# A change to a kernel

A Trainium2 kernel in raw Bass. Each change is traced through the code before it is run; then its result is given, and at the end why.

## The inputs

From the reference program:

~~~python
kernel_name = 'mk_lm_tower_d2_tok_ids768_r4_0ce7c9'
~~~

The reference program's inputs, by name, type and shape:

~~~text
x: int32 [4, 1024]
L0_tok_weight: float32 [192, 50257]
L0_attn_W_qkv: float32 [12, 16, 48]
L0_attn_b_qkv: float32 [12, 48]
L0_attn_W_out: float32 [192, 192]
L0_attn_b_out: float32 [192]
L0_ffn_router_w: float32 [192, 8]
L0_ffn_router_b: float32 [8]
L0_ffn_w1: float32 [8, 192, 512]
L0_ffn_w2: float32 [8, 192, 512]
L0_ffn_w3: float32 [8, 512, 192]
L1_attn_w_qkv: float32 [576, 192]
L1_attn_b_qkv: float32 [576]
L1_attn_w_proj: float32 [192, 192]
L1_attn_b_proj: float32 [192]
L1_attn_projection: float32 [64, 16]
L1_ffn_w_router: float32 [8, 192]
L1_ffn_expert_bias: float32 [8]
L1_ffn_Wg: float32 [8, 384, 192]
L1_ffn_Wu: float32 [8, 384, 192]
L1_ffn_Wd: float32 [8, 192, 384]
L1_ffn_sg: float32 [384, 192]
L1_ffn_su: float32 [384, 192]
L1_ffn_sd: float32 [192, 384]
~~~

## The kernel

This version passes the check below. Parts that the changes do not touch are left out, as marked.

~~~python
from contextlib import ExitStack, contextmanager
import numpy as np
import concourse.bass as bass
from concourse import mybir
F32 = mybir.dt.float32
BF16 = mybir.dt.bfloat16
I32 = mybir.dt.int32
U32 = mybir.dt.uint32
ALU = mybir.AluOpType
ACT = mybir.ActivationFunctionType
AX = mybir.AxisListType
P = 128
D = 192
DB = D - P
B, S = 4, 1024
T = B * S
NT = T // P
CT = 4
CHUNK = CT * P
TB = S // P
H, HD = 12, 16
GH = 4
NG = H // GH
GD = GH * HD
E = 8
EPS = 1e-5
SCALE0 = float(D) ** -0.5
PARTS = 3
Q_STACK = (0, 0, 1, 1, 0, 2)
K_STACK = (0, 1, 0, 1, 2, 0)
SK = len(Q_STACK) * HD
# ... lines 32 to 39 stand in the diff
    taken = []
    def new_sem(name, start=START):
        taken.append(nc.alloc_semaphore(name))
        if start:
            nc.sync.sem_inc(taken[-1], start)
        return taken[-1]
    yield new_sem
    nc.clear_and_free_semaphores(taken)
    nc.all_engine_barrier()
class Chain:
    def __init__(self, eng, sem, per_turn=0, turn=0):
        self.eng, self.sem, self.base, self.n, self.per_turn = eng, sem, turn * per_turn, 0, per_turn
    def __call__(self, ins):
        self.n += 1
        ins.then_inc(self.sem, 1)
        self.eng.wait_ge(self.sem, START + self.base + self.n)
def sems(new_sem, names):
    return {n: new_sem(n) for n in names.split()}
def layer_norm_stats(nc, dve, link, tiles, stats, mv, var_eps, var_ready):
    dve.nop(nofuse=True)
    for j, tile in enumerate(tiles):
        last = nc.vector.bn_stats(stats[:, j, :], tile)
    link(last)
    dve.nop(nofuse=True)
    for j in range(len(tiles)):
        last = nc.vector.bn_aggr(mv[:, j, :], stats[:, j, :])
    link(last)
    nc.vector.tensor_scalar(var_eps, mv[:, :, 1], EPS, None, ALU.add).then_inc(var_ready, 1)
# ... lines 68 to 74 left out
        last = nc.vector.tensor_scalar(normed[:, j, :], tile, mv[:, j, 0:1], tmp[:, j:j + 1],
                                       ALU.subtract, ALU.mult)
    return last
def pipeline(eng, turns, start, step, finish):
    start()
    step((0, 0), None, (1, 0))
    with eng.Fori(0, turns - 1) as i:
        step((1, i), (0, i), (0, i + 1))
        step((0, i + 1), (1, i), (1, i + 1))
    step((1, turns - 1), (0, turns - 1), None)
    finish()
def load_stacks(eng, s, b, g):
    for which, (stack, order) in enumerate(((s.q_stack, Q_STACK), (s.k_stack, K_STACK))):
        for k, part in enumerate(order):
            src = s.qk_parts[which, part, bass.ds(b * D + g * GD, GD), :]
            eng.dma_start(stack[k * HD:(k + 1) * HD, g, :, :],
                          src.rearrange("(s r) t -> r s t", r=HD)).then_inc(s.loaded[g], 16)
def embed_and_project(nc, a, s):
    with ExitStack() as ctx:
        new_sem = ctx.enter_context(semaphores(nc))
        def sb(name, shape, dt=F32):
            return ctx.enter_context(nc.sbuf_tensor("ep_" + name, shape, dt))
        h, v_nat, ps = s.h, s.v_nat, s.psum
        ids = sb("ids", [P, NT], I32)
        w_a = sb("w_a", [P, 2, P])
        w_b = sb("w_b", [DB, P])
        wv_a = sb("wv_a", [P, D])
        wv_b = sb("wv_b", [DB + 1, D])
        bias = sb("bias", [P, 3])
# ... lines 104 to 115 left out
        two = {n: [new_sem(f"ep_{n}{u}") for u in range(2)] for n in
               ("var", "std", "xn", "xt_ps", "xt", "v_ps", "high", "middle", "low", "sent")}
# ... lines 118 to 122 left out
        def _(pool):
# ... lines 124 to 129 left out
            for chunk in range(-GATHERED_AHEAD, NT // CT):
                for t in range((chunk + GATHERED_AHEAD) * CT, min((chunk + GATHERED_AHEAD + 1) * CT, NT)):
                    if t >= TB:
                        pool.wait_ge(gathered[t % TB], 16 * (t // TB))
                    pool.indirect_dma_start(out=h[:, t, :], out_offset=None, in_=a["table"],
                                            in_offset=bass.IndirectOffsetOnAxis(ap=ids[:, t:t + 1], axis=0)
# ... lines 136 to 160 left out
        def _(dve):
            nc.vector.memset(xt_b[DB:DB + 1, :, :], 1.0).then_inc(m["ep_ones"], 1)
            def tiles_of(u, k):
                return [h[:, k * TB + (u * CT + j), :] for j in range(CT)]
            def chain(u, k):
# ... lines 166 to 186 left out
            def step(this, prev, nxt):
# ... lines 188 to 203 left out
        def _(act):
# ... lines 205 to 217 left out
            def step(this, prev, nxt):
                u, k = this
                for r in range(3):
# ... lines 221 to 224 left out
                    nc.scalar.activation(parts[:, u, r, 0, :], ps[:, PS_QK + r, :], ACT.Identity,
                                         bias=bias[:, r:r + 1]).then_inc(two["high"][u], 1)
# ... lines 227 to 230 left out
            def finish():
                for u in range(2):
                    act.wait_ge(two["sent"][u], START + 64)
                load_stacks(act, s, 0, 0)
            pipeline(act, B, start, step, finish)
        @block.tensor
        def _(pe):
# ... lines 238 to 240 left out
            def transpose(u, k, prev):
                pe.wait_ge(two["xn"][u], START + k + 1)
                if prev:
                    pe.wait_ge(two["xt"][prev[0]], START + 2 * (prev[1] + 1))
# ... lines 245 to 248 left out
            def step(this, prev, nxt):
                u, k = this
                pe.wait_ge(two["xt"][u], START + 2 * (k + 1))
                for r in range(3):
                    if prev:
                        pe.wait_ge(two["high"][prev[0]], START + 3 * prev[1] + r + 1)
# ... lines 255 to 270 left out
def softmax_attention(nc, s):
    with ExitStack() as ctx:
        new_sem = ctx.enter_context(semaphores(nc))
        def sb(name, shape, dt=F32):
            return ctx.enter_context(nc.sbuf_tensor("sa_" + name, shape, dt))
        ps, v_nat, attn = s.psum, s.v_nat, s.attn
# ... lines 277 to 282 left out
        qst, kst, loaded = s.q_stack, s.k_stack, s.loaded
# ... lines 284 to 290 left out
        max_dram = nc.dram_tensor("max_rows_dram", [NG, GH * TB, P], BF16, kind="Internal").ap()
        def per_group(name):
            return [new_sem(f"sa_{name}{g}") for g in range(NG)]
        max_stored, max_loaded, v_ready = map(per_group, ("max_stored", "max_loaded", "v_ready"))
        scores_done, exp_done, pv_done, max_done = map(per_group, ("scores_done", "exp_done", "pv_done", "max_done"))
# ... lines 296 to 303 stand in the diff
        nc.all_engine_barrier()
        block = ctx.enter_context(nc.Block())
        def max_units(g, first, last):
            return [("max", g, k // (2 * TB), k // 2 % TB, k % 2) for k in range(first, last)]
        UNITS = GH * TB * 2
        AHEAD = 5
        PER = UNITS // STEPS
        before = max_units(0, 0, UNITS) + [("rows", 0, 0), ("rows", 0, 1)] + max_units(1, 0, AHEAD * PER)
# ... lines 312 to 334 left out
        place = {last: {u: n for n, u in enumerate(order(last))} for last in (False, True)}
# ... lines 336 to 347 left out
        def _(sp):
            for g in range(1, NG):
                load_stacks(sp, s, 0, g)
# ... lines 351 to 360 stand in the diff
                        n1, b1 = ((g + 1) % NG, b + (g + 1) // NG)
                        for half in range(2):
                            r, k = uses(b, place[last][("rows", n1, half)])
                            sp.wait_ge(ring_free[r], START + k + 1)
                            sp.nop(nofuse=True)
                        load_max(sp, n1, b1)
                    if not last:
# ... lines 368 to 374 stand in the diff
            pool.wait_ge(v_init, START + 1)
            nc.gpsimd.memset(v_ext[:, :, :, :, HD:HD + 1], 1.0).then_inc(v_init, 1)
            pool.wait_ge(v_init, START + 2)
            nc.gpsimd.memset(kst[SK:SK + 1, :, :, :], 1.0).then_inc(ones_row, 1)
            pool.wait_ge(ones_row, START + 1)
            with pool.Fori(0, B) as b:
# ... lines 381 to 386 left out
        def _(dve):
            def consume(b, n, unit, r, k):
# ... lines 389 to 395 left out
                elif kind == "rows":
                    nc.vector.tensor_scalar(max_rows[:, g, unit[2], :], slot[0:HD, 0:P], -1.0, None,
                                            ALU.mult).then_inc(ring_free[r], 1)
                else:
# ... lines 400 to 403 left out
                    dst = attn[:, bass.ds(b * TB + half * IT, IT), g * GD:(g + 1) * GD]
                    nc.vector.tensor_tensor(dst.rearrange("p i (s d) -> p i s d", s=GH), heads[:, :, :, 0:HD],
                                            inv[:, half].unsqueeze(3).to_broadcast([P, IT, GH, HD]),
                                            ALU.mult).then_inc(ring_free[r], 1)
            def combine(g, turn, n):
                for i in range(n - SLOTS + 1, n + 1):
                    r, k = turn(i)
# ... lines 411 to 417 stand in the diff
                consume(0, n, unit, n % SLOTS, n // SLOTS)
            def sequence(b, last):
                units = order(last)
                newest = {unit[1]: max(i for i, u in enumerate(units[:n]) if u[:2] == ("max", unit[1]))
                          for n, unit in enumerate(units) if unit[0] == "rows"}
                combine_at = {g: min(last_max + SLOTS, place[last][("rows", g, 0)]) for g, last_max in newest.items()}
# ... lines 424 to 433 left out
        def _(act):
            def exps(b, g, st):
# ... lines 436 to 446 left out
            def copy_out(b, g, half, last):
                act.wait_ge(pv_done[g], START + STEPS * b + TB * (half + 1))
# ... lines 449 to 466 left out
        def _(pe):
# ... lines 468 to 507 left out
            for n, unit in enumerate(before):
                if unit[0] == "max" and unit[2:] == (0, 0, 0):
                    pe.wait_ge(loaded[unit[1]], START + 16 * LOADS)
# ... lines 511 to 517 left out
            def sequence(b, last):
                n = 0
                for g in range(NG):
                    for st in range(STEPS):
# ... lines 522 to 525 left out
                        for what in ORDER:
# ... lines 527 to 532 left out
                            elif left:
                                unit = left.pop(0)
                                ug = unit[1]
                                if unit[2:] == (0, 0, 0):
                                    pe.wait_ge(loaded[ug], START + 16 * LOADS * ((b if ug > g else b + 1) + 1))
# ... lines 538 to 545 left out
def close_attention(nc, a, s, layer):
    with ExitStack() as ctx:
        new_sem = ctx.enter_context(semaphores(nc))
        def sb(name, shape, dt=F32):
            return ctx.enter_context(nc.sbuf_tensor(f"ca{layer}_" + name, shape, dt))
        h, attn, ps = s.h, s.attn, s.psum
        router = a[f"w{layer}_router"]
        RB = router.shape[0] - P
        wo_a = sb("wo_a", [P, D])
        wo_b = sb("wo_b", [DB + 1, D])
        wr_a = sb("wr_a", [P, E])
        wr_b = sb("wr_b", [RB, E])
# ... lines 558 to 564 stand in the diff
        mv = sb("mv", [P, 2, CT, 2])
        var_eps = sb("var_eps", [P, 2, CT])
        std = sb("std", [P, 2, CT])
        tmp = sb("tmp", [P, 2, CT])
        weights, ones, chain = (new_sem(f"ca{layer}_{n}") for n in ("weights", "ones", "chain"))
        two = {n: [new_sem(f"ca{layer}_{n}{u}") for u in range(2)] for n in
               ("rows", "rows_ps", "rows_act", "out_ps", "var", "std", "x2", "x2_ps", "x2_act", "x2_dve",
                "logits_ps", "logits", "kept", "added")}
# ... lines 573 to 578 stand in the diff
                             (wr_a[:], router[0:P, :]), (wr_b[:], router[P:, :])):
# ... lines 580 to 590 stand in the diff
                pool.wait_ge(two["rows_ps"][u], START + k)
                pool.nop(nofuse=True)
                nc.gpsimd.tensor_copy(rows[:, u], attn[:, tiles_of((u, k)), :]).then_inc(two["rows"][u], 1)
                pool.wait_ge(two["rows"][u], START + k + 1)
            def keep(u, k):
                pool.wait_ge(two["x2"][u], START + k + 1)
                pool.nop(nofuse=True)
                nc.gpsimd.tensor_copy(attn[:, tiles_of((u, k)), :], x2[:, u]).then_inc(two["kept"][u], 1)
# ... lines 599 to 607 stand in the diff
            nc.vector.memset(x2_tb[DB:DB + 1, :, :], 1.0).then_inc(ones, 1)
            def copy_x2(u, k):
                dve.wait_ge(two["x2_ps"][u], START + k + 1)
                dve.wait_ge(two["logits_ps"][u], START + k)
# ... lines 612 to 617 left out
            def step(this, prev, nxt):
                u, k = this
                link = Chain(dve, chain, 7, 2 * k + u)
                for half in range(2):
                    dve.wait_ge(two["out_ps"][u], START + 2 * k + half + 1)
                    tiles = h[:, tiles_of(this, 2 * half, 2), :]
                    nc.vector.tensor_tensor(tiles, tiles, ps[:, PS_O + half, 0:2 * D].rearrange(
                        "p (t d) -> p t d", d=D), ALU.add).then_inc(two["added"][u], 1)
                if prev:
                    copy_x2(*prev)
                dve.wait_ge(two["added"][u], START + 2 * k + 2)
                tiles = [h[:, k * TB + (u * CT + j), :] for j in range(CT)]
# ... lines 630 to 636 stand in the diff
                    copy_logits(*prev)
            def finish():
                copy_x2(1, B - 1)
                copy_logits(1, B - 1)
            pipeline(dve, B, lambda: None, step, finish)
        @block.scalar
        def _(act):
# ... lines 644 to 652 left out
            def step(this, prev, nxt):
# ... lines 654 to 660 left out
            def start():
                act.wait_ge(ones, START + 2)
# ... lines 663 to 665 left out
        def _(pe):
            pe.wait_ge(weights, START + 64)
            pe.wait_ge(ones, START + 2)
# ... lines 669 to 678 left out
            def transpose_x2(u, k):
                pe.wait_ge(two["x2"][u], START + k + 1)
                pe.wait_ge(*before(two["x2_act"], u, k))
                pe.wait_ge(*before(two["x2_dve"], u, k))
                transposes(x2[:, u], PS_XA, PS_XB).then_inc(two["x2_ps"][u], 1)
# ... lines 684 to 703 left out
            def step(this, prev, nxt):
# ... lines 705 to 711 left out
            def finish():
                transpose_x2(1, B - 1)
                compute_logits(1, B - 1)
            pipeline(pe, B, lambda: transpose_rows(0, 0), step, finish)
def blocks_of(k):
    n = k * NT + E - 1
    return n + n % 2
def route(nc, a, s, layer, k_top):
    with ExitStack() as ctx:
        new_sem = ctx.enter_context(semaphores(nc))
# ... lines 722 to 727 stand in the diff
        all_ones = sb("all_ones", [P, P])
        expert_i = sb("expert_i", [P, E], I32)
        block_i = sb("block_i", [P, NBLK], I32)
        expert_f = sb("expert_f", [P, E])
        block_f = sb("block_f", [P, NBLK])
        bias = sb("bias", [P, E])
        top = sb("top", [P, NT])
        shifted = sb("shifted", [P, NT, E])
        exps = sb("exps", [P, NT, E])
# ... lines 737 to 745 stand in the diff
        count_i = sb("count_i", [P, E], I32)
        n_blocks = sb("n_blocks", [P, E])
        end_block = sb("end_block", [P, E])
        start_row = sb("start_row", [P, E])
# ... lines 750 to 760 stand in the diff
        def _(sp):
            if layer == 1:
                sp.dma_start(bias[:], a["b1_expert"]).then_inc(m["bias"], 16)
        @block.gpsimd
# ... lines 765 to 770 stand in the diff
                                    pattern=[[1, P]], channel_multiplier=-1).then_inc(m["ones"], 1)
        @block.tensor
        def _(pe):
            pe.wait_ge(m["ones"], START + 2)
            pe.wait_ge(m["chosen"], START + k_top)
# ... lines 776 to 781 stand in the diff
            nc.scalar.activation(exps[:], shifted[:], ACT.Exp).then_inc(m["exps"], 1)
        @block.vector
        def _(dve):
            link = Chain(dve, m["chain"])
            def over(x, shape):
                return x.to_broadcast(shape)
            te = [P, NT, E]
            link(nc.vector.tensor_reduce(top[:], s.logits[:], AX.X, ALU.max))
            nc.vector.tensor_tensor(shifted[:], s.logits[:], over(top[:].unsqueeze(2), te),
                                    ALU.subtract).then_inc(m["shifted"], 1)
            dve.wait_ge(m["exps"], START + 1)
            link(nc.vector.tensor_reduce(total[:], exps[:], AX.X, ALU.add))
            link(nc.vector.reciprocal(total[:], total[:]))
            link(nc.vector.tensor_tensor(scores[:], exps[:], over(total[:].unsqueeze(2), te), ALU.mult))
            ranked = scores
            if layer == 1:
# ... lines 798 to 821 stand in the diff
                link(nc.vector.tensor_scalar(weight_sum[:], weight_sum[:], 1e-9, None, ALU.add))
                link(nc.vector.reciprocal(weight_sum[:], weight_sum[:]))
                for k in range(k_top):
                    link(nc.vector.tensor_tensor(s.gate[:, k, :], s.gate[:, k, :], weight_sum[:], ALU.mult))
            dve.wait_ge(m["ranks"], START + 1)
            link(nc.vector.tensor_copy(tile_sum[:].rearrange("p t e -> p (t e)"), ps[:, 1, 0:KT * E]))
            dve.wait_ge(m["ones"], START + 2)
# ... lines 829 to 838 left out
            link(nc.vector.tensor_scalar(start_row[:], start_row[:], float(P), None, ALU.mult))
            kte = [P, KT, E]
            link(nc.vector.tensor_tensor(place[:], run_sum[:].rearrange("p e t -> p t e"), tile_sum[:], ALU.subtract))
            link(nc.vector.tensor_tensor(place[:], place[:], ps[:, 0, 0:KT * E].rearrange("p (t e) -> p t e", e=E),
                                         ALU.add))
            link(nc.vector.tensor_tensor(place[:], place[:], over(start_row[:].unsqueeze(1), kte), ALU.add))
# ... lines 845 to 850 stand in the diff
                link(nc.vector.memset(owner[:], float(E)))
            link(nc.vector.tensor_tensor(reached[:], over(block_f[:].unsqueeze(2), nbe),
# ... lines 853 to 860 stand in the diff
            return ctx.enter_context(nc.sbuf_tensor(f"ex{layer}_" + name, shape, dt))
        F = (F0, F1)[layer]
        FC = F // P
        NE = E + layer
        BEFORE = LEAD * layer
        KT = k_top * NT
# ... lines 867 to 873 stand in the diff
        xt = sb("xt", [P, 2, 2, P])
        w_b = sb("w_b", [P, 2, F])
        silu = sb("silu", [P, 2, F])
# ... lines 877 to 887 stand in the diff
            rows = sb("rows", [P, BUFS, k_top, PAIR, D])
            landed = [[new_sem(f"ex_landed{p}_{i}", start=0) for i in range(k_top * PAIR)] for p in range(BUFS)]
            weighted, out_stored = (new_sem("ex_" + n) for n in ("weighted", "out_stored"))
            summed = [new_sem(f"ex_summed{p}") for p in range(BUFS)]
        nc.all_engine_barrier()
        block = ctx.enter_context(nc.Block())
        PS_X, PS_GATE, PS_UP, PS_G, PS_Y = 0, 1, 3, 5, 7
        def routed(k):
            return not isinstance(k, int) or FIRST <= k < LAST
        def shared_tile(k):
# ... lines 898 to 920 stand in the diff
                    for p in range(BUFS):
                        if c:
                            pool.wait_ge(summed[p], START + k_top * c)
                        for k in range(k_top):
                            for j in range(PAIR):
                                i = k * NT + (BUFS * c + p) * PAIR + j
                                pool.indirect_dma_start(out=rows[:, p, k, j, :], out_offset=None, in_=y_rows,
                                                        in_offset=bass.IndirectOffsetOnAxis(ap=s.place[:, i:i + 1],
                                                                                            axis=0)
# ... lines 930 to 950 stand in the diff
                for i in range(0, NT // PAIR, 2):
                    for p in (i % BUFS, (i + 1) % BUFS):
                        sp.wait_ge(summed[p], START + k_top * (i // BUFS + 1))
                    first, n = i * PAIR, 2 * PAIR
                    sp.dma_start(out[first * P:(first + n) * P, :].rearrange("(t p) d -> p t d", p=P),
                                 s.h[:, first:first + n, :]).then_inc(out_stored, 16)
                sp.wait_ge(out_stored, START + 16 * NT // (2 * PAIR))
        @block.scalar
        def _(act):
            def copy_x(k):
                act.wait_ge(x_ps, START + k + 1)
                act.wait_ge(up_ps, START + 2 * k)
                nc.scalar.copy(xt[:].rearrange("p u v c -> p (u v c)"), ps[:, PS_X, :]).then_inc(xt_done, 1)
            def activate(k, u):
                act.wait_ge(gate_ps, START + 2 * k + u + 1)
                act.wait_ge(g_done, START + 2 * k)
                nc.scalar.activation(silu[:, u, :], ps[:, PS_GATE + u, 0:F], ACT.Silu).then_inc(silu_done, 1)
            def step(k):
# ... lines 969 to 978 left out
        def _(dve):
            def product(k, u):
                dve.wait_ge(silu_done, START + 2 * k + u + 1)
                dve.wait_ge(up_ps, START + 2 * k + u + 1)
                dve.wait_ge(g_ps, START + 2 * k)
                nc.vector.tensor_tensor(g[:, u, :], silu[:, u, :], ps[:, PS_UP + u, 0:F], ALU.mult
                                        ).then_inc(g_done, 1)
            def copy_g(k, u):
                dve.wait_ge(g_ps, START + 2 * k + u + 1)
                dve.wait_ge(y_ps, START + k)
                nc.vector.tensor_copy(g_t[:, u, :], ps[:, PS_G + u, 0:F]).then_inc(g_t_done, 1)
            def take_y(k):
                dve.wait_ge(y_ps, START + k + 1)
                if routed(k):
                    dve.wait_ge(stored, START + 16 * (k - FIRST))
                    nc.vector.tensor_copy(y[:].rearrange("p u d -> p (u d)"), ps[:, PS_Y, 0:2 * D]
                                          ).then_inc(y_done, 1)
                else:
                    tiles = s.h[:, shared_tile(k):shared_tile(k) + 2, :]
                    nc.vector.tensor_tensor(tiles, tiles, ps[:, PS_Y, 0:2 * D].rearrange("p (u d) -> p u d", d=D),
                                            ALU.add).then_inc(y_done, 1)
            def step(k):
# ... lines 1001 to 1004 left out
            def mix(n):
# ... lines 1006 to 1009 left out
                for k in range(k_top):
                    weight = s.gate[:, k, pair].unsqueeze(2).to_broadcast([P, PAIR, D])
                    nc.vector.tensor_tensor(rows[:, p, k], rows[:, p, k], weight, ALU.mult).then_inc(weighted, 1)
                for k in range(k_top):
                    dve.wait_ge(weighted, START + k_top * n + k + 1)
                    dve.wait_ge(summed[p], START + k_top * c + k)
# ... lines 1016 to 1037 left out
        def _(pe):
            pe.wait_ge(s.experts_loaded, START + 16 * s.n_expert_loads)
# ... lines 1040 to 1043 left out
            class Weights:
                def __init__(self, k):
                    self.e = [pe.snap(r, min_val=0, max_val=E - 1) for r in next_owner] if routed(k) else None
                def up(self, u, which):
                    if self.e:
                        return up_a[:, which, bass.ds(self.e[u], 1), :].rearrange("p o f -> p (o f)")
                    return up_a[:, which, NE - 1, :]
                def down(self, u, c):
                    if self.e:
                        return down[:, bass.ds(self.e[u], 1), c, :].rearrange("p o d -> p (o d)")
# ... lines 1054 to 1060 stand in the diff
                    for v in range(2):
                        part = 2 * u + v
                        last = nc.tensor.transpose(ps[:, PS_X, part * P:(part + 1) * P], src[:, v * DB:v * DB + P],
                                                   s.ident[:])
                last.then_inc(x_ps, 1)
            def half_rows(k):
                pe.wait_ge(xt_done, START + k + 1)
                pe.wait_ge(g_done, START + 2 * k)
                if routed(k):
                    pe.wait_ge(w_b_done, START + 2 * (k + 1 - FIRST))
# ... lines 1071 to 1074 left out
                last.then_inc(half_done, 1)
# ... lines 1076 to 1080 left out
            def transpose_g(k):
                for u in range(2):
                    pe.wait_ge(g_done, START + 2 * k + u + 1)
# ... lines 1084 to 1086 left out
                    last.then_inc(g_ps, 1)
            def down_project(k, w):
                pe.wait_ge(y_done, START + k)
                for u in range(2):
                    pe.wait_ge(g_t_done, START + 2 * k + u + 1)
# ... lines 1092 to 1094 left out
                last.then_inc(y_ps, 1)
            def step(k, following):
# ... lines 1097 to 1121 left out
def relu_attention(nc, a, s, y_rows):
    with ExitStack() as ctx:
        new_sem = ctx.enter_context(semaphores(nc))
        def sb(name, shape, dt=F32):
            return ctx.enter_context(nc.sbuf_tensor("ra_" + name, shape, dt))
        h, attn, ps = s.h, s.attn, s.psum
# ... lines 1128 to 1130 left out
        HEADS = 2
        PAIRS = H // HEADS
        PA = 4
        R = 32
        NORM = float(HD) ** -0.25
# ... lines 1136 to 1144 left out
        bias = sb("bias", [P, 3])
# ... lines 1146 to 1154 left out
        xt = sb("xt", [P, 2, 2, CHUNK])
# ... lines 1156 to 1188 left out
        place = {unit: n for n, unit in enumerate(order)}
# ... lines 1190 to 1207 left out
        def _(pool):
            def gather(c):
# ... lines 1210 to 1214 left out
                for j in range(CT):
                    t = c * CT + j
                    pool.indirect_dma_start(out=rows[:, u, j, :], out_offset=None, in_=y_rows,
                                            in_offset=bass.IndirectOffsetOnAxis(ap=s.place[:, t:t + 1], axis=0)
                                            ).then_inc(landed[u][j], 16)
            def close_experts(c):
# ... lines 1221 to 1223 left out
                chunk = slice(c * CT, (c + 1) * CT)
# ... lines 1225 to 1241 left out
        def _(dve):
# ... lines 1243 to 1245 left out
            def close_experts(c):
                for sem in landed[c % 2]:
                    dve.wait_ge(sem, 16)
                chunk = slice(c * CT, (c + 1) * CT)
# ... lines 1250 to 1253 left out
            def prepare(c):
                u = c % 2
                tiles = [h[:, c * CT + j, :] for j in range(CT)]
# ... lines 1257 to 1321 left out
        def _(act):
# ... lines 1323 to 1329 left out
            def copy_qk(c):
                for r in range(3):
                    unit = ("qk", c, r)
                    act.wait_ge(*full(unit))
                    nc.scalar.activation(qk[:, c % 2, r, :], ps[:, bank(unit), :], ACT.Identity,
                                         bias=half_bias[:, r:r + 1], scale=NORM).then_inc(ring_free[bank(unit)], 1)
# ... lines 1336 to 1366 left out
        def _(pe):
# ... lines 1368 to 1437 left out
            def accumulate(c):
# ... lines 1439 to 1447 left out
                for j in range(CT):
                    first, final = u == 0 and j == 0, u == 1 and j == CT - 1
# ... lines 1450 to 1510 left out
def expert_weights(nc, a, layer):
    up_a, up_b, down = (a[f"e{layer}_{n}"] for n in ("up_a", "up_b", "down"))
    with ExitStack() as ctx:
        new_sem = ctx.enter_context(semaphores(nc))
        def sb(name, shape):
            return ctx.enter_context(nc.sbuf_tensor(f"w_e{layer}_{name}", shape, F32))
        tiles = sb("up_a", up_a.shape), sb("up_b", [P] + list(up_b.shape[2:])), sb("down", down.shape)
# ... lines 1518 to 1524 stand in the diff
            return ctx.enter_context(nc.sbuf_tensor(name, shape, dt))
        def scratch(name, shape, dt=F32):
            return nc.dram_tensor(name, shape, dt, kind="Internal").ap()
        s = Stores()
        s.psum = ctx.enter_context(nc.psum_tensor("psum", [P, 8, 512], F32))
        s.h = sb("h", [P, NT, D])
        s.attn = sb("attn", [P, NT, D])
        s.ident = sb("ident", [P, P])
# ... lines 1533 to 1541 stand in the diff
              nc.sbuf_tensor("k_stack", [SK + 1, NG, GH, S], BF16) as s.k_stack):
            s.loaded = [new_sem(f"stacks_loaded{g}") for g in range(NG)]
            embed_and_project(nc, a, s)
            softmax_attention(nc, s)
# ... lines 1546 to 1556 stand in the diff
             L1_ffn_Wd, L1_ffn_sg, L1_ffn_su, L1_ffn_sd):
    f = np.float32
    def rows_of(w, n):
        full = np.zeros((n * P, w.shape[-1]), f)
# ... lines 1561 to 1617 left out
~~~

## The check

Each version is built for the chip and then run in the instruction-level simulator with its race detector on. The run must end, and the outputs must be finite and agree with the reference within bounds. A version can fail by a data race, a semaphore race, a deadlock, NaN or inf, wrong values, a read of memory that it has not written, or a refusal by the build. The simulator fills memory that was never written with NaN and refuses most reads of bytes that still belong to an earlier tile.

## Change 1, to the kernel above

~~~diff
--- before.py
+++ after.py
@@ -32,8 +32,8 @@
 M_FEAT = 64
 KERNEL_EPS = 0.001
 F0, F1 = 512, 384
-LEAD = NT // 2
-MIXED_IN_TAIL = (1, 1, 2, 2, 2, 2, 1)
+LEAD = 6
+MIXED_IN_TAIL = (0, 1, 1, 2, 1, 2, 1, 2, 1, 2, 1, 1)
 START = 1
 @contextmanager
 def semaphores(nc):
@@ -296,8 +296,6 @@
         ring_full = [new_sem(f"sa_ring_full{r}") for r in range(SLOTS)]
         ring_free = [new_sem(f"sa_ring_free{r}") for r in range(SLOTS)]
         out_copied = [new_sem(f"sa_out_copied{r}") for r in range(2)]
-        zeros = sb("zeros", [P, D])
-        zeroed, zeros_stored = (new_sem("sa_" + n) for n in ("zeroed", "zeros_stored"))
         inv_done, v_init, ones_row = (new_sem("sa_" + n)
                                       for n in ("inv_done", "v_init", "ones_row"))
         LOADS = 2 * len(Q_STACK)
@@ -351,10 +349,6 @@
             for n in (UNITS, UNITS + 1):
                 sp.wait_ge(ring_free[n % SLOTS], START + n // SLOTS + 1)
             load_max(sp, 0, 0)
-            sp.wait_ge(zeroed, START + 1)
-            for x_rows, n in zip(s.x_rows, (blocks_of(1), blocks_of(2))):
-                sp.dma_start(x_rows[0:n * P, :].rearrange("(n p) d -> p n d", p=P),
-                             zeros[:].unsqueeze(1).to_broadcast([P, n, D])).then_inc(zeros_stored, 16)
             def sequence(b, last):
                 for g in range(NG):
                     if not (last and g == NG - 1):
@@ -368,7 +362,6 @@
                         sp.wait_ge(scores_done[g], START + 2 * STEPS * (b + 1))
                         load_stacks(sp, s, b + 1, g)
             turns(sp, sequence)
-            sp.wait_ge(zeros_stored, START + 32)
         @block.gpsimd
         def _(pool):
             nc.gpsimd.memset(v_ext[:], 0.0).then_inc(v_init, 1)
@@ -411,7 +404,6 @@
                     dve.wait_ge(ring_free[r], START + k + 1)
                 nc.vector.tensor_tensor(row_max[:, g], half_max[:, g, :, :, 0], half_max[:, g, :, :, 1],
                                         ALU.max).then_inc(max_done[g], 1)
-            nc.vector.memset(zeros[:], 0.0).then_inc(zeroed, 1)
             for n, unit in enumerate(before):
                 if unit[0] == "rows" and unit[2] == 0:
                     combine(unit[1], lambda i: (i % SLOTS, i // SLOTS), n - 1)
@@ -558,7 +550,7 @@
         rows = sb("rows", [P, 2, CT, D])
         rows_ta = sb("rows_ta", [P, 2, CHUNK])
         rows_tb = sb("rows_tb", [DB + 1, 2, CHUNK])
-        x2 = sb("x2", [P, 2, CT, D])
+        x2 = s.x2
         x2_ta = sb("x2_ta", [P, 2, CHUNK])
         x2_tb = sb("x2_tb", [DB + 1, 2, CHUNK])
         stats = sb("stats", [P, 2, CT, 6])
@@ -573,6 +565,9 @@
         nc.all_engine_barrier()
         block = ctx.enter_context(nc.Block())
         PS_A, PS_B, PS_O, PS_XA, PS_XB, PS_L = 0, 1, 2, 4, 5, 6
+        def tiles_of(chunk, first=0, n=CT):
+            u, k = chunk
+            return bass.ds(k * TB + (u * CT + first), n)
         @block.sync
         def _(sp):
             for dst, src in ((wo_a[:], a[f"w{layer}_out"][0:P, :]), (wo_b[:], a[f"w{layer}_out"][P:D + 1, :]),
@@ -580,11 +575,13 @@
                 sp.dma_start(dst, src).then_inc(weights, 16)
             for dst, src in s.expert_weights:
                 sp.dma_start(dst, src).then_inc(s.experts_loaded, 16)
+            tokens = s.x_tokens[layer].rearrange("(t p) d -> p t d", p=P)
+            with sp.Fori(0, B) as k:
+                for u in range(2):
+                    sp.wait_ge(two["x2"][u], START + k + 1)
+                    sp.dma_start(tokens[:, tiles_of((u, k)), :], x2[:, u]).then_inc(s.x_saved[u], 16)
         def before(sem, u, k):
             return (sem[1], START + k) if u == 0 else (sem[0], START + k + 1)
-        def tiles_of(chunk, first=0, n=CT):
-            u, k = chunk
-            return bass.ds(k * TB + (u * CT + first), n)
         @block.gpsimd
         def _(pool):
             def take(u, k):
@@ -599,9 +596,12 @@
             def step(this, prev, nxt):
                 if nxt:
                     take(*nxt)
-                if prev:
+                if prev and layer == 1:
                     keep(*prev)
-            pipeline(pool, B, lambda: take(0, 0), step, lambda: keep(1, B - 1))
+            def finish():
+                if layer == 1:
+                    keep(1, B - 1)
+            pipeline(pool, B, lambda: take(0, 0), step, finish)
         @block.vector
         def _(dve):
             nc.vector.memset(rows_tb[DB:DB + 1, :, :], 1.0).then_inc(ones, 1)
@@ -630,7 +630,9 @@
                 layer_norm_stats(nc, dve, link, tiles, stats[:, u], mv[:, u], var_eps[:, u], two["var"][u])
                 dve.wait_ge(two["std"][u], START + k + 1)
                 dve.wait_ge(two["x2_ps"][u], START + k)
-                dve.wait_ge(two["kept"][u], START + k)
+                dve.wait_ge(s.x_saved[u], START + 16 * k)
+                if layer == 1:
+                    dve.wait_ge(two["kept"][u], START + k)
                 layer_norm_apply(nc, link, tiles, x2[:, u], mv[:, u], var_eps[:, u], std[:, u],
                                  tmp[:, u]).then_inc(two["x2"][u], 1)
                 if prev:
@@ -722,6 +724,8 @@
         def sb(name, shape, dt=F32):
             return ctx.enter_context(nc.sbuf_tensor(f"ro{layer}_" + name, shape, dt))
         NBLK, KT = blocks_of(k_top), k_top * NT
+        TABLE_BUFS = 4
+        TAKEN = -1e30
         BEFORE = LEAD * layer
         ps = s.psum
         before_me = sb("before_me", [P, P])
@@ -737,9 +741,18 @@
         total = sb("total", [P, NT])
         scores = sb("scores", [P, NT, E])
         choice = sb("choice", [P, NT, E])
-        best = sb("best", [P, NT, 8])
-        best_i = sb("best_i", [P, NT, 8], U32)
-        best_f = sb("best_f", [P, NT, 8])
+        best = sb("best", [P, NT])
+        tied = sb("tied", [P, NT, E])
+        expert_up = sb("expert_up", [P, E])
+        slot_i = sb("slot_i", [P, P], I32)
+        token_i = sb("token_i", [P, NT], I32)
+        slot_f = sb("slot_f", [P, P])
+        token_f = sb("token_f", [P, NT])
+        place_i = sb("place_i", [P, KT], I32)
+        place_block = sb("place_block", [P, KT])
+        place_slot = sb("place_slot", [P, KT])
+        in_slot = sb("in_slot", [P, TABLE_BUFS, P])
+        in_block = sb("in_block", [P, TABLE_BUFS, NBLK])
         chosen = sb("chosen", [P, k_top, NT, E])
         tile_sum = sb("tile_sum", [P, KT, E])
         run_sum = sb("run_sum", [P, E, KT])
@@ -750,11 +763,11 @@
         place = sb("place", [P, KT, E])
         place_f = sb("place_f", [P, KT])
         reached = sb("reached", [P, NBLK, E])
-        owner = sb("owner", [P, NBLK + 2 * BEFORE])
+        owner = sb("owner", [P, NBLK + BEFORE])
         picked = sb("picked", [P, NT, E])
         weight_sum = sb("weight_sum", [P, NT])
         m = {n: new_sem(f"ro{layer}_{n}") for n in
-             ("chain", "ones", "iota", "shifted", "exps", "chosen", "ranks", "bias")}
+             ("chain", "ones", "iota", "shifted", "exps", "chosen", "ranks", "bias", "table_row", "table")}
         nc.all_engine_barrier()
         block = ctx.enter_context(nc.Block())
         @block.sync
@@ -765,6 +778,8 @@
         def _(pool):
             nc.gpsimd.iota(expert_i[:], [[1, E]], base=0, channel_multiplier=0).then_inc(m["iota"], 1)
             nc.gpsimd.iota(block_i[:], [[1, NBLK]], base=0, channel_multiplier=0).then_inc(m["iota"], 1)
+            nc.gpsimd.iota(slot_i[:], [[1, P]], base=0, channel_multiplier=0).then_inc(m["iota"], 1)
+            nc.gpsimd.iota(token_i[:], [[P, NT]], base=0, channel_multiplier=1).then_inc(m["iota"], 1)
             nc.gpsimd.memset(all_ones[:], 1.0).then_inc(m["ones"], 1)
             pool.wait_ge(m["ones"], START + 1)
             nc.gpsimd.affine_select(out=before_me[:], in_=all_ones[:], compare_op=ALU.is_gt, fill=0.0, base=0,
@@ -776,6 +791,10 @@
             flat = chosen[:].rearrange("p k t e -> p (k t e)")
             nc.tensor.matmul(ps[:, 0, 0:KT * E], before_me[:], flat, start=True, stop=True)
             nc.tensor.matmul(ps[:, 1, 0:KT * E], all_ones[:], flat, start=True, stop=True).then_inc(m["ranks"], 1)
+            for i in range(KT):
+                pe.wait_ge(m["table_row"], START + 2 * (i + 1))
+                nc.tensor.matmul(ps[:, 2, 0:NBLK], in_slot[:, i % TABLE_BUFS, :], in_block[:, i % TABLE_BUFS, :],
+                                 start=(i == 0), stop=(i == KT - 1)).then_inc(m["table"], 1)
         @block.scalar
         def _(act):
             act.wait_ge(m["shifted"], START + 1)
@@ -798,24 +817,31 @@
                 dve.wait_ge(m["bias"], START + 16)
                 link(nc.vector.tensor_tensor(choice[:], scores[:], over(bias[:].unsqueeze(1), te), ALU.add))
                 ranked = choice
-            for t in range(NT):
-                last = nc.vector.max(best[:, t, :], ranked[:, t, :])
-            link(last)
-            for t in range(NT):
-                last = nc.vector.max_index(best_i[:, t, :], best[:, t, :], ranked[:, t, :])
-            link(last)
-            link(nc.vector.tensor_copy(best_f[:], best_i[:]))
-            dve.wait_ge(m["iota"], START + 2)
+            dve.wait_ge(m["iota"], START + 4)
             link(nc.vector.tensor_copy(expert_f[:], expert_i[:]))
+            link(nc.vector.tensor_scalar(expert_up[:], expert_f[:], float(E), None, ALU.subtract))
+            for k in range(k_top):
+                if layer == 0:
+                    best_k = total
+                else:
+                    best_k = best
+                    link(nc.vector.tensor_reduce(best[:], ranked[:], AX.X, ALU.max))
+                link(nc.vector.tensor_tensor(tied[:], ranked[:], over(best_k[:].unsqueeze(2), te), ALU.is_equal))
+                link(nc.vector.tensor_tensor(tied[:], tied[:], over(expert_up[:].unsqueeze(1), te), ALU.mult))
+                link(nc.vector.tensor_reduce(best[:], tied[:], AX.X, ALU.min))
+                nc.vector.tensor_tensor(chosen[:, k], over(expert_up[:].unsqueeze(1), te),
+                                        over(best[:].unsqueeze(2), te), ALU.is_equal).then_inc(m["chosen"], 1)
+                dve.wait_ge(m["chosen"], START + k + 1)
+                if k + 1 < k_top:
+                    link(nc.vector.tensor_scalar(tied[:], chosen[:, k], TAKEN, None, ALU.mult))
+                    link(nc.vector.tensor_tensor(choice[:], choice[:], tied[:], ALU.add))
             link(nc.vector.tensor_copy(block_f[:], block_i[:]))
-            for k in range(k_top):
-                nc.vector.tensor_tensor(chosen[:, k], over(expert_f[:].unsqueeze(1), te),
-                                        over(best_f[:, :, k:k + 1], te), ALU.is_equal).then_inc(m["chosen"], 1)
+            link(nc.vector.tensor_copy(slot_f[:], slot_i[:]))
+            link(nc.vector.tensor_copy(token_f[:], token_i[:]))
             if layer == 0:
                 link(nc.vector.tensor_copy(s.gate[:, 0, :], total[:]))
             else:
                 for k in range(k_top):
-                    dve.wait_ge(m["chosen"], START + k + 1)
                     link(nc.vector.tensor_tensor(picked[:], scores[:], chosen[:, k], ALU.mult))
                     link(nc.vector.tensor_reduce(s.gate[:, k, :], picked[:], AX.X, ALU.add))
                 link(nc.vector.tensor_tensor(weight_sum[:], s.gate[:, 0, :], s.gate[:, 1, :], ALU.add))
@@ -845,6 +871,19 @@
             link(nc.vector.tensor_tensor(place[:], place[:], chosen[:].rearrange("p k t e -> p (k t) e"), ALU.mult))
             link(nc.vector.tensor_reduce(place_f[:], place[:], AX.X, ALU.add))
             link(nc.vector.tensor_copy(s.place[:, 0:KT], place_f[:]))
+            link(nc.vector.tensor_copy(place_i[:], place_f[:]))
+            link(nc.vector.tensor_scalar(place_i[:], place_i[:], P.bit_length() - 1, None, ALU.arith_shift_right))
+            link(nc.vector.tensor_copy(place_block[:], place_i[:]))
+            link(nc.vector.tensor_scalar(place_slot[:], place_block[:], float(P), None, ALU.mult))
+            link(nc.vector.tensor_tensor(place_slot[:], place_f[:], place_slot[:], ALU.subtract))
+            for i in range(KT):
+                buf, t = i % TABLE_BUFS, i % NT
+                if i >= TABLE_BUFS:
+                    dve.wait_ge(m["table"], START + i - TABLE_BUFS + 1)
+                nc.vector.tensor_scalar(in_slot[:, buf, :], slot_f[:], place_slot[:, i:i + 1], None, ALU.is_equal
+                                        ).then_inc(m["table_row"], 1)
+                nc.vector.tensor_scalar(in_block[:, buf, :], block_f[:], place_block[:, i:i + 1], token_f[:, t:t + 1],
+                                        ALU.is_equal, ALU.mult).then_inc(m["table_row"], 1)
             nbe = [P, NBLK, E]
             routed = owner[:, BEFORE:BEFORE + NBLK]
             if BEFORE:
@@ -853,8 +892,10 @@
                                          over(end_block[:].unsqueeze(1), nbe), ALU.is_ge))
             link(nc.vector.tensor_reduce(routed, reached[:], AX.X, ALU.add))
             link(nc.vector.tensor_scalar(routed, routed, float(E - 1), None, ALU.min))
-            link(nc.vector.tensor_copy(s.owner[:, 0:NBLK + 2 * BEFORE], owner[:]))
-def experts(nc, a, s, layer, k_top, x_rows, y_rows, out):
+            link(nc.vector.tensor_copy(s.owner[:, 0:NBLK + BEFORE], owner[:]))
+            dve.wait_ge(m["table"], START + KT)
+            nc.vector.tensor_copy(s.slot_tokens[:, 0:NBLK], ps[:, 2, 0:NBLK])
+def experts(nc, a, s, layer, k_top, x_tokens, y_rows, out):
     with ExitStack() as ctx:
         new_sem = ctx.enter_context(semaphores(nc))
         def sb(name, shape, dt=F32):
@@ -867,7 +908,7 @@
         ROUTED = blocks_of(k_top) // 2
         FIRST = BEFORE // 2
         LAST = FIRST + ROUTED
-        PAIRS = LAST + FIRST
+        PAIRS = LAST + (NT // 2 - FIRST) * layer
         ps = s.psum
         up_a, up_b, down = s.up_a, s.up_b, s.down
         x = sb("x", [P, 2, D])
@@ -877,11 +918,10 @@
         g = sb("g", [P, 2, F])
         g_t = sb("g_t", [P, 2, F])
         y = sb("y", [P, 2, D])
-        (loaded, x_ps, xt_done, half_done, gate_ps, silu_done, up_ps, g_done, g_ps, g_t_done, y_ps, y_done, stored,
-         w_b_done, rows_placed) = (new_sem(f"ex{layer}_{n}") for n in (
-             "loaded", "x_ps", "xt", "half", "gate_ps", "silu", "up_ps", "g", "g_ps", "g_t", "y_ps", "y", "stored",
-             "w_b", "rows_placed"))
-        scattered = [new_sem(f"ex{layer}_scattered{i}", start=0) for i in range(8)]
+        (x_ps, xt_done, half_done, gate_ps, silu_done, up_ps, g_done, g_ps, g_t_done, y_ps, y_done, stored,
+         w_b_done) = (new_sem(f"ex{layer}_{n}") for n in (
+             "x_ps", "xt", "half", "gate_ps", "silu", "up_ps", "g", "g_ps", "g_t", "y_ps", "y", "stored", "w_b"))
+        x_landed = [new_sem(f"ex{layer}_x_landed{u}", start=0) for u in range(2)]
         if layer == 1:
             PAIR, BUFS = 2, 4
             ROUNDS = NT // (BUFS * PAIR)
@@ -898,23 +938,29 @@
             return 2 * k if k < FIRST else LEAD + 2 * (k - LAST)
         @block.gpsimd
         def _(pool):
-            for i in range(KT):
-                pool.indirect_dma_start(out=x_rows, out_offset=bass.IndirectOffsetOnAxis(ap=s.place[:, i:i + 1], axis=0),
-                                        in_=s.attn[:, i % NT, :], in_offset=None).then_inc(scattered[i % 8], 16)
             def own_weights(k):
-                pool.wait_ge(half_done, START + k)
                 for u in range(2):
                     e = pool.value_load(s.owner[0:1, bass.ds(2 * k + u, 1)], min_val=0, max_val=E - 1)
                     nc.gpsimd.tensor_copy(w_b[:, u, :], up_b[:, bass.ds(e, 1), :].rearrange("p o f -> p (o f)")
                                           ).then_inc(w_b_done, 1)
+            def gather_x(n):
+                if n:
+                    pool.wait_ge(x_ps, START + FIRST + n)
+                for u in range(2):
+                    slots = s.slot_tokens[:, 2 * n + u:2 * n + u + 1]
+                    pool.indirect_dma_start(out=x[:, u, :], out_offset=None, in_=x_tokens,
+                                            in_offset=bass.IndirectOffsetOnAxis(ap=slots, axis=0)
+                                            ).then_inc(x_landed[u], 16)
+            for u in range(2):
+                pool.wait_ge(s.x_saved[u], START + 16 * B)
+            gather_x(0)
             pool.wait_ge(s.experts_loaded, START + 16 * s.n_expert_loads)
-            if layer == 0:
-                own_weights(0)
-            for i in range(8):
-                pool.wait_ge(scattered[i], 16 * (KT // 8))
-            pool.nop(nofuse=True).then_inc(rows_placed, 1)
-            with pool.Fori(max(FIRST, 1), LAST) as k:
-                own_weights(k)
+            for n in range(ROUTED):
+                if FIRST + n:
+                    pool.wait_ge(half_done, START + FIRST + n)
+                own_weights(FIRST + n)
+                if n + 1 < ROUTED:
+                    gather_x(n + 1)
             if layer == 1:
                 pool.wait_ge(stored, START + 16 * ROUTED)
                 for c in range(ROUNDS):
@@ -930,21 +976,11 @@
                                                         ).then_inc(landed[p][k * PAIR + j], 16)
         @block.sync
         def _(sp):
-            def load(n):
-                if n:
-                    sp.wait_ge(x_ps, START + FIRST + n)
-                sp.dma_start(x[:], x_rows[2 * n * P:(2 * n + 2) * P, :].rearrange("(u p) d -> p u d", p=P)
-                             ).then_inc(loaded, 16)
             def store(n):
                 sp.wait_ge(y_done, START + FIRST + n + 1)
                 sp.dma_start(y_rows[2 * n * P:(2 * n + 2) * P, :].rearrange("(u p) d -> p u d", p=P), y[:]
                              ).then_inc(stored, 16)
-            sp.wait_ge(rows_placed, START + 1)
-            load(0)
-            load(1)
             for n in range(ROUTED):
-                if n + 2 < ROUTED:
-                    load(n + 2)
                 store(n)
             sp.wait_ge(stored, START + 16 * ROUTED)
             if layer == 1:
@@ -1054,7 +1090,8 @@
                     return down[:, NE - 1, c, :]
             def transpose_x(k):
                 if routed(k):
-                    pe.wait_ge(loaded, START + 16 * (k - FIRST + 1))
+                    for u in range(2):
+                        pe.wait_ge(x_landed[u], 16 * (k - FIRST + 1))
                 pe.wait_ge(xt_done, START + k)
                 for u in range(2):
                     src = x[:, u, :] if routed(k) else s.attn[:, shared_tile(k) + u, :]
@@ -1518,7 +1555,8 @@
         full, half = tiles[0], tiles[1]
         loads = [(full[:, 0], up_a[:, 0]), (full[0:DB, 1], up_a[DB:P, 1]), (full[DB:P, 1], up_b[:, 1]),
                  (half[DB:P], up_b[:, 0]), (half[0:DB], up_a[0:DB, 1]), (tiles[2][:], down)]
-        yield tiles, loads, new_sem(f"experts{layer}_loaded")
+        x2 = ctx.enter_context(nc.sbuf_tensor(f"x2_{layer}", [P, 2, CT, D], F32))
+        yield tiles, loads, new_sem(f"experts{layer}_loaded"), x2, [new_sem(f"x{layer}_saved{u}") for u in range(2)]
 def tower(nc, a, out):
     with ExitStack() as ctx:
         def sb(name, shape, dt=F32):
@@ -1533,9 +1571,10 @@
         s.logits = sb("logits", [P, NT, E])
         s.gate = sb("gate", [P, 2, NT])
         s.place = sb("place", [P, 2 * NT], U32)
-        s.owner = sb("owner", [P, blocks_of(2) + NT], I32)
+        s.owner = sb("owner", [P, blocks_of(2) + LEAD], I32)
+        s.slot_tokens = sb("slot_tokens", [P, blocks_of(2)], U32)
         s.qk_parts = scratch("qk_parts", [2, PARTS, B * D, S], BF16)
-        s.x_rows = [scratch(f"x_rows{i}", [blocks_of(i + 1) * P, D]) for i in range(2)]
+        s.x_tokens = [scratch(f"x_tokens{i}", [T, D]) for i in range(2)]
         y_rows = [scratch(f"y_rows{i}", [blocks_of(i + 1) * P, D]) for i in range(2)]
         with (semaphores(nc) as new_sem, nc.sbuf_tensor("v_nat", [P, NT, D], F32) as s.v_nat,
               nc.sbuf_tensor("q_stack", [SK + 1, NG, GH, S], BF16) as s.q_stack,
@@ -1546,11 +1585,12 @@
         for layer, k_top in enumerate((1, 2)):
             if layer == 1:
                 relu_attention(nc, a, s, y_rows[0])
-            with expert_weights(nc, a, layer) as ((s.up_a, s.up_b, s.down), s.expert_weights, s.experts_loaded):
+            with expert_weights(nc, a, layer) as (
+                    (s.up_a, s.up_b, s.down), s.expert_weights, s.experts_loaded, s.x2, s.x_saved):
                 s.n_expert_loads = len(s.expert_weights)
                 close_attention(nc, a, s, layer)
                 route(nc, a, s, layer, k_top)
-                experts(nc, a, s, layer, k_top, s.x_rows[layer], y_rows[layer], out)
+                experts(nc, a, s, layer, k_top, s.x_tokens[layer], y_rows[layer], out)
 def _layouts(x, L0_tok_weight, L0_attn_W_qkv, L0_attn_b_qkv, L0_attn_W_out, L0_attn_b_out, L0_ffn_router_w,
              L0_ffn_router_b, L0_ffn_w1, L0_ffn_w2, L0_ffn_w3, L1_attn_w_qkv, L1_attn_b_qkv, L1_attn_w_proj,
              L1_attn_b_proj, L1_attn_projection, L1_ffn_w_router, L1_ffn_expert_bias, L1_ffn_Wg, L1_ffn_Wu,
~~~

### Trace

1. The diff, in order.
- Constants: `LEAD` 16 to 6; `MIXED_IN_TAIL` 7 entries (sum 11) to 12 entries (sum 15).
- `softmax_attention`: `zeros`, `zeroed`, `zeros_stored`, the fill of `x_rows` and its waits go.
- `close_attention`: `x2` becomes `s.x2`; SP stores it to `x_tokens` on `x_saved[u]`; `keep` runs only in layer 1; DVE gains an `x_saved` wait.
- `route`: argmax by comparisons, two more iotas, `place_i/block/slot`, a table matmul in bank 2, `owner` of `NBLK + BEFORE`, new `slot_tokens`.
- `experts`: scatters and SP loads go; `gather_x` on `x_landed[u]`; pool loop unrolled; new `PAIRS`.
- `expert_weights`, `tower`: `x2`, `x_saved`, `x_tokens` and `slot_tokens` are created.

2. Removed zero fill. It gave padded rows of `x_rows` finite data. Both the writer (`memset`, two DMAs) and its waits (`zeroed`, `zeros_stored`) go. The new source is `x_tokens` of [4096, 192], so padding must be judged from the index table in step 7.

3. SP store. Who writes `x2` before `sp.dma_start(tokens[:, tiles_of((u, k)), :], x2[:, u])`? `layer_norm_apply(...).then_inc(two["x2"][u], 1)`, awaited as START+k+1. `x_saved` starts at 1. The DVE waits 1, 17, 33, 49 before writing k = 0..3. The store of trip k is issued only after the write of trip k, so no later DMA can fill an earlier wait. The final wait on pool is START+16*B = 65 for both u, as four stores give. The mixing of two in-flight DMAs on one semaphore, of which the Trainium skill warns in its DMA page, cannot occur: each trip waits for the earlier full 16.

4. Can the store outlive its source? `x2` and `x_saved` belong to `expert_weights`, which closes after `experts`; pool has waited 65 there. Does the tile order match? `tiles_of` gives k*8 + u*4, four tiles, the same as `h[:, k * TB + (u * CT + j), :]`; DRAM row is tile*128 + partition. Closed. In layer 0 nobody waits on `kept`, and `experts` has no shared tiles there, so it does not need `attn`. In layer 1 the `kept` wait and `keep` remain together.

5. Argmax, layer 0. `shifted` at the maximum is x - x = 0. If Exp(0) is 1, that score is 1*`total`, equal bit for bit to `best_k = total`. `expert_up` is -8..-1; `tied*expert_up` with a minimum picks the lowest tied expert. `chosen` compares that value. Could it select none? Only if Exp(0) were not 1; the Trainium skill's ScalarE page puts the error near 0 at a segment midpoint and does not give Exp(0). A reference exponential gives 1.
Layer 1: `best` is the maximum of `choice` itself, so equality is certain. After trip 0, `choice + chosen*(-1e30)` removes the winner. Every reuse of `tied` and `best` follows a `link` or `dve.wait_ge(m["chosen"], START + k + 1)`. PE waits START+k_top, which is reached.

6. Iotas: four increments on `m["iota"]`, one wait of START+4 before any read. `token_i` = 128*t + p, the DRAM row of step 4. `place_i`: `tensor_copy` makes an exact int, and the shift by 7 has int32 in and out. Place 300 gives block 2, slot 300-256 = 44. Maximum 72*128 = 9216, below 2^24. The two pointer scalars of `in_block` are both fp32, so they share one dtype, as the skill demands of two scalars in one instruction.

7. Table loop. Row i uses buffer i%4. DVE increments `table_row` twice per i; PE waits START+2(i+1): 3 for i=0, 11 for i=4, 129 for i=63. DVE reuse: i=4 waits START+1 (matmul 0 done), i=63 waits START+60 (matmul 59, the same buffer 3). PE needs only rows DVE issues in order, and those wait only on older matmuls: no cycle. Operands: in_slot [128,128] and in_block [128,72] give 72 columns in one bank.
Flags: start at i=0 only, one group in bank 2. DVE reads banks 0 and 1 after `ranks`, and reads bank 2 only after `table` reaches START+KT, so no PSUM collision. Layer 0 has 32 matmuls, 40 columns.
Values: each (slot, block) gets at most one token below 4096, all others zero. An unused slot gets 0, hence row 0 of `x_tokens`, written and finite. The fill of step 2 is not needed.

8. `slot_tokens` copy has no increment. Could the pool read it early? It is the last DVE instruction of the block; then come the block's end, the clear and `nc.all_engine_barrier()`, and `experts` has another barrier. The kernel already passes `s.logits` between phases that way. The body of `Block` is unseen; a trailing plain instruction rests on its end draining the engine. Widths: gathers read columns 0..2*ROUTED-1, 39 or 71, all written.

9. Gather. `x_landed` starts at 0; PE waits 16*(k-FIRST+1). `gather_x(n+1)` waits `x_ps` START+FIRST+n+1, that is, the transpose of pair n, which itself waited for both gathers. So `x` is free and only one DMA per semaphore is in flight. Last trip, layer 1: n=35, wait 576 on PE, 36 gathers. Matches.

10. Deadlock on pool? Order: gather 0, own 0, gather 1, own 1. `gather_x(1)` waits the transpose of pair 0, needing only gather 0 and earlier `xt_done`. `own_weights(FIRST+n)` waits `half_done` START+FIRST+n, the previous pair's rows; that pair's `w_b` was given one trip before. In layer 1 the three leading shared pairs give START+3 without pool. No cycle. `w_b_done` is 2 per trip as before. The integer `k` unrolls 72 `value_load` calls in layer 1. Whether the builder recycles their registers is not printed; that remains a risk, not a finding.

11. `LEAD = 6`: FIRST=3, ROUTED=36, LAST=39, PAIRS=39+13=52. `shared_tile`: 0,2,4, then 6 at k=39 and 30 at k=51: all 32 tiles once. Layer 0: FIRST=0, LAST=20=PAIRS. `owner` is 78 = 2*LAST entries, inside `s.owner` of 78. Could PE read the old tail 78..103? `Weights` takes owners only `if routed(k)`; the load of `next_owner` is left out. Layer 0 already had exactly 2*LAST written entries, so a load beyond LAST would have had no data there.

12. Mixing. Cumulative mixes by tail index: 0,1,2,4,5,7,8,10,11,13,14,15; last pair mixed at indices 9,10,11 is 12,13,14, and the shared pair 3+t is 12,13,14. It never exceeds the shared pair 3+t, but is level with it at these last indices. SP sends `h` on `summed` alone, so a `take_y` lagging behind the mix would race; the interleaving lines are left out. Old lists had 7 entries for 8 tail steps, the new one 12 for 13: the same form. The printed lines show no violation.

13. Space: `x2` costs 6144 bytes, now held through `route` and `experts`. The layer 0 weights are 72 KiB, `h` and `attn` 48 KiB, far from the roughly 208 KiB limit. Closed.

14. Weighing. No certain fault remains. The riskiest new access is the indirect read of `x_tokens` through `slot_tokens`; `pool.wait_ge(s.x_saved[u], START + 16 * B)` and `dve.wait_ge(m["table"], START + KT)` with the phase barrier close it. Residual doubts are the unrolled `value_load` registers and the tight mix schedule. The forecast is a pass.

Verdict before the run: it passes the check (chance of passing: 80 in 100).

### Result

The version passed the check.

## Why change 1 passed

A near version failed with a data race:

~~~text
RaceCondition: Single-core race (core 0)
WRITE(ro0_reached) without proper synchronization with prior op READ(ca0_x2) that updates x0_saved0 to 65, but this WRITE only waited on x0_saved0 >= 49 since its last clear or decrement (769 increments before that are not counted). The prior op is SDMA packets on HWDGE queue of SP (qSPDynamicHW) engines 0,1,2,3,4,5,6,7,8,9,10,11,12,13,14,15 (#210 on engine 0).
[cut]
~~~

From that version to this one:

~~~diff
--- before.py
+++ after.py
@@ -551,5 +551,5 @@
         rows_ta = sb("rows_ta", [P, 2, CHUNK])
         rows_tb = sb("rows_tb", [DB + 1, 2, CHUNK])
-        x2 = sb("x2", [P, 2, CT, D])
+        x2 = s.x2
         x2_ta = sb("x2_ta", [P, 2, CHUNK])
         x2_tb = sb("x2_tb", [DB + 1, 2, CHUNK])
@@ -922,5 +922,5 @@
          w_b_done) = (new_sem(f"ex{layer}_{n}") for n in (
              "x_ps", "xt", "half", "gate_ps", "silu", "up_ps", "g", "g_ps", "g_t", "y_ps", "y", "stored", "w_b"))
-        x_landed = [new_sem(f"ex{layer}_x_landed{u}") for u in range(2)]
+        x_landed = [new_sem(f"ex{layer}_x_landed{u}", start=0) for u in range(2)]
         if layer == 1:
             PAIR, BUFS = 2, 4
@@ -1092,5 +1092,5 @@
                 if routed(k):
                     for u in range(2):
-                        pe.wait_ge(x_landed[u], START + 16 * (k - FIRST + 1))
+                        pe.wait_ge(x_landed[u], 16 * (k - FIRST + 1))
                 pe.wait_ge(xt_done, START + k)
                 for u in range(2):
@@ -1556,5 +1556,6 @@
         loads = [(full[:, 0], up_a[:, 0]), (full[0:DB, 1], up_a[DB:P, 1]), (full[DB:P, 1], up_b[:, 1]),
                  (half[DB:P], up_b[:, 0]), (half[0:DB], up_a[0:DB, 1]), (tiles[2][:], down)]
-        yield tiles, loads, new_sem(f"experts{layer}_loaded"), [new_sem(f"x{layer}_saved{u}") for u in range(2)]
+        x2 = ctx.enter_context(nc.sbuf_tensor(f"x2_{layer}", [P, 2, CT, D], F32))
+        yield tiles, loads, new_sem(f"experts{layer}_loaded"), x2, [new_sem(f"x{layer}_saved{u}") for u in range(2)]
 def tower(nc, a, out):
     with ExitStack() as ctx:
@@ -1586,5 +1587,5 @@
                 relu_attention(nc, a, s, y_rows[0])
             with expert_weights(nc, a, layer) as (
-                    (s.up_a, s.up_b, s.down), s.expert_weights, s.experts_loaded, s.x_saved):
+                    (s.up_a, s.up_b, s.down), s.expert_weights, s.experts_loaded, s.x2, s.x_saved):
                 s.n_expert_loads = len(s.expert_weights)
                 close_attention(nc, a, s, layer)
~~~

The place most easily broken is the tail of the SP stores in `close_attention`. The DVE waits `dve.wait_ge(s.x_saved[u], START + 16 * k)` reach only 49 (k = 3), so nothing in that block waits for the fourth store, which raises the semaphore to 65. The DMA may still be reading `x2` when `route` starts.

This version keeps the bytes reserved: `x2` is allocated in `expert_weights`, whose scope spans `route` and `experts`, and is used through `x2 = s.x2`. The wait for 65 is `pool.wait_ge(s.x_saved[u], START + 16 * B)` in `experts`, before the first gather and before that scope closes.

In the near version `x2 = sb("x2", ...)` was freed when `close_attention` closed, and `route` reused its bytes. The message says so: WRITE(ro0_reached) against READ(ca0_x2), with 65 needed and only 49 waited for. The block end and `nc.all_engine_barrier()` did not order that DMA read. The deciding rule comes from the message. The DMA page agrees that only the full increment shows completion.

The two versions also differ in the start value of `x_landed`. The DMA page wants a DMA semaphore at 0 on first use, and `start=0` with the wait `16 * (k - FIRST + 1)` fits that. The printed message does not concern it.

The trace in hindsight. The forecast was right. Step 4 decided it: it asked whether the store can outlive its source and closed that with the scope of `expert_weights` and the wait for 65. Step 3 gave the counts 1, 17, 33, 49 and 65. 

The pass settles, for the simulator, the 72 unrolled `value_load` calls of step 10, the level mixing schedule of step 12, the unincremented `slot_tokens` copy of step 8 and the Exp(0) equality of step 5.

Steps 8, 10, 11 and 12 rested partly on unseen `Block` internals, register handling or left-out lines. Step 5 assumed that Exp(0) is 1. The chip's value there is not run.

To carry over. When a change adds DMA stores from a phase-local buffer, compare the highest semaphore value waited for before the buffer is freed with the value after the last store. A phase barrier did not order the outstanding DMA read here.
